# A change to a kernel

A Trainium2 kernel in raw Bass. Each change is traced through the code before it is run; then its result is given, and at the end why.

## The inputs

The reference program's inputs, by name, type and shape:

~~~text
x: float32 [3125, 256]
src: int32 [50000]
dst: int32 [50000]
edge_attr_16: float32 [50000, 16]
L0_gnn_mW1: float32 [528, 512]
L0_gnn_mb1: float32 [512]
L0_gnn_mW2: float32 [512, 256]
L0_gnn_mb2: float32 [256]
L0_gnn_uW1: float32 [512, 512]
L0_gnn_ub1: float32 [512]
L0_gnn_uW2: float32 [512, 256]
L0_gnn_ub2: float32 [256]
L1_gnn_W1: float32 [256, 256]
L1_gnn_b1: float32 [256]
L1_gnn_W2: float32 [256, 256]
L1_gnn_b2: float32 [256]
L1_gnn_W3: float32 [256, 256]
L1_gnn_b3: float32 [256]
~~~

## The kernel

This version passes the check below. Parts that the changes do not touch are left out, as marked.

~~~python
from contextlib import ExitStack
import concourse.bass as bass
from concourse import mybir
P = 128
ALU = mybir.AluOpType
ACT = mybir.ActivationFunctionType
AX = mybir.AxisListType
F32 = mybir.dt.float32
BF16 = mybir.dt.bfloat16
F16 = mybir.dt.float16
U16 = mybir.dt.uint16
F32R = mybir.dt.float32r
I32 = mybir.dt.int32
N = 3125
E = 50000
D = 256
HID = 512
EF = 16
# ... lines 19 to 27 left out
LASTC = E - FULLP * COLS
PADKEY = NW * P
WINS = NW + 1
CHK = 7
CW = 458
# ... lines 33 to 36 left out
PAIRS = E // (2 * P) + NW
NT = 2 * PAIRS
FREE = 2 * -(-E // (2 * P))
NS = -(-(-(-E // P) + NW * CHK) // 8) * 8
LT = NT + 2
BANKS = 4
HG = 5
KT = -(-NT // P)
# ... lines 45 to 50 stand in the diff
ROW = 2 + SPLITS * EF // 2
EW = SPLITS * EF
LC = 4
assert NT % LC == 0
CHUNK = 512
CHUNKS = N // CHUNK
PER = CHUNK // P
HEAVY = 4096
assert CHUNKS * CHUNK == (NW - 1) * P and E // HEAVY < P // 2 and TAIL <= P // 2
assert COLS * P >= E and COLS * P - E <= 2 * P and BLOCKS * CH == COLS and (NT - FREE) % 2 == 0 and CHK * CW >= NW * P
assert LEAD + 2 * NW + 1 < BLOCKS and BINS <= 256
# ... lines 62 to 68 left out
class Names:
# ... lines 70 to 73 left out
    def ps(self, name, shape, dt=F32):
        return self.stack.enter_context(self.nc.psum_tensor(name, shape, dt))
    def sem(self, name):
        return self.stack.enter_context(self.nc.semaphore(name))
class Chain:
    def __init__(self, eng, sem):
        self.eng, self.sem, self.n = eng, sem, 0
# ... lines 81 to 84 left out
def sort_and_embed(nc, io, dr, keep):
    TLAG = 3
    with ExitStack() as stack:
# ... lines 88 to 146 left out
        spread = late32[:, 2 * NS:2 * NS + 4 * P].rearrange("p (n q k) -> p n q k", n=2, q=2)
# ... lines 148 to 189 left out
        pT = g.ps("pT", [P, HID])
# ... lines 191 to 202 left out
        consts = g.sem("consts")
# ... lines 204 to 249 left out
        def _(sp):
# ... lines 251 to 259 left out
            def load_feat(m):
                if m >= 2:
                    sp.wait_ge(rest_ready, 2 * (m - 1))
                at = m * 2 * CH * EF
                sp.dma_start(feat[0:EVENP, m % 2, :, :].rearrange("p t f -> p (t f)"),
                             feat_rows[0:EVENP, at:at + 2 * CH * EF]).then_inc(feat_in[m % 2], 16)
                sp.dma_start(feat[EVENP:FULLP, m % 2, :, :].rearrange("p t f -> p (t f)"),
                             feat_rows[EVENP:FULLP, at:at + 2 * CH * EF]).then_inc(feat_in[m % 2], 16)
                size = 2 * CH * EF if m < LASTC // (2 * CH) else LASTC * EF - at
                if size > 0:
                    sp.dma_start(feat[FULLP:FULLP + 1, m % 2, :, :].rearrange("p t f -> p (t f)")[:, 0:size],
                                 feat_last[:, at:at + size]).then_inc(feat_in[m % 2], 16)
# ... lines 272 to 316 left out
        def _(pool):
# ... lines 318 to 325 left out
            nc.gpsimd.iota(step_i[:, :], [[1, NS]], base=0, channel_multiplier=0).then_inc(set_up, 1)
# ... lines 327 to 340 left out
        def _(act):
# ... lines 342 to 352 left out
            act.dma_start(we[:, :], io["L0_gnn_mW1"][2 * D:2 * D + EF, :]).then_inc(w_in, 16)
            act.dma_start(b1[:, :], io["L0_gnn_mb1"].rearrange("(p n) -> p n", p=1)).then_inc(w_in, 16)
            act.dma_start(uw1_h[:, :, :], io["L0_gnn_uW1"][0:D, :].rearrange("(k p) n -> p k n", p=P)).then_inc(u_in, 16)
# ... lines 356 to 359 left out
            def upper_parts(k):
# ... lines 361 to 365 left out
                nc.scalar.copy(hi3, e.unsqueeze(2).to_broadcast([P, CH, 3, EF])).then_inc(hi3_ready, 1)
# ... lines 367 to 389 left out
            for k in range(BLOCKS):
# ... lines 391 to 395 left out
                if odd == 1 and 0 <= s < NW:
# ... lines 397 to 400 left out
                    nc.scalar.copy(hT[:, s % 2, :], pT[:, 0:D]).then_inc(ht_ready, 1)
# ... lines 402 to 406 left out
                if odd == 0 and 0 <= s - 1 < NW:
                    w = s - 1
                    act.wait_ge(a_done, w + 1)
                    nc.scalar.copy(a_part(w, 0), pA[:, :]).then_inc(a_hi, 1)
                if odd == 1 and 0 <= s - 1 < NW:
# ... lines 412 to 417 left out
                    nc.scalar.copy(bst[:, w % 2, :], pB[:, :]).then_inc(b_ready, 1)
# ... lines 419 to 430 left out
        def _(dve):
# ... lines 432 to 447 left out
            for b in range(WINS):
                v.tensor_scalar(onehot_src[:, b, :], hi16[0][:, :], float(b), None, ALU.is_equal).then_inc(hist_ready, 1)
# ... lines 450 to 453 left out
            for c in range(CHK):
                v.tensor_scalar(onehot_ck[:, :, c, :], ck[:, :].rearrange("p (n j) -> p n j", j=2 * CH), float(c), None,
                                ALU.is_equal).then_inc(hist_ready, 1)
# ... lines 457 to 461 left out
            v.memset(ones[:, :], 1.0).then_inc(consts, 1)
            v.memset(X[:, CH, :, :], 0.0).then_inc(consts, 1)
# ... lines 464 to 478 left out
            for s in range(CH):
                v.scalar_tensor_tensor(out=share[:, s, :], in0=same_ck[:, :], scalar=earlier[:, s:s + 1],
                                       in1=before_ck[:, :], op0=ALU.mult, op1=ALU.add).then_inc(consts, 1)
            dve.wait_ge(consts, 2 + CH)
            def bins_of(k):
                if k >= 2:
                    dve.wait_ge(moved_on, k - 1)
                for j in range(CH):
                    v.tensor_scalar(U[:, k % 2, j, :], bin_iota[:, :], bin_f[:, k * CH + j:k * CH + j + 1], None,
                                    ALU.is_equal).then_inc(u_ready, 1)
# ... lines 489 to 509 left out
            v.tensor_copy(bin_iota[:, :], bins_i[:, :]).then_inc(consts, 1)
            v.tensor_scalar(before16[:, :], keep.iota[:, :], part[:, 0:1], None, ALU.is_gt).then_inc(consts, 1)
            dve.wait_ge(consts, 4 + CH)
            bins_of(0)
            v.tensor_scalar(upto16[:, :], keep.iota[:, :], part[:, 0:1], None, ALU.is_le).then_inc(consts, 1)
            v.tensor_copy(keep.iota16[:, :], keep.iota[:, :]).then_inc(consts, 1)
            v.tensor_scalar(keep.ident[:, :], keep.iota[:, :], part[:, 0:1], None, ALU.is_equal).then_inc(consts, 1)
            v.tensor_scalar(keep.ident16[:, :], keep.iota[:, :], part[:, 0:1], None, ALU.is_equal).then_inc(consts, 1)
            v.tensor_scalar(before_m[:, :], keep.iota[:, :], part[:, 0:1], None, ALU.is_gt).then_inc(consts, 1)
            v.tensor_copy(ck_row[:, :], ck_i[:, :, :].rearrange("p w c -> p (w c)")).then_inc(consts, 1)
            v.tensor_copy(step_f[:, :], step_i[:, :]).then_inc(consts, 1)
            dve.wait_ge(consts, 11 + CH)
# ... lines 522 to 545 left out
            def lower_parts(k):
                dve.wait_ge(mid2_ready, k + 1)
                f16 = ring16[:, k % RING, :, :]
                v.tensor_tensor(f16[:, :, 4 + 5 * EF:4 + 6 * EF], rest[:, k % 2, :, :],
                                f16[:, :, 4 + 3 * EF:4 + 4 * EF], ALU.subtract).then_inc(payload, 1)
            def targets_of(k):
# ... lines 552 to 557 left out
                for t in range(CH):
                    at = k * CH + t
# ... lines 560 to 565 left out
            def layer_norm():
# ... lines 567 to 573 left out
                v.tensor_tensor(we_part[2][:, :], we_r[:, :], we_part[1][:, :], ALU.subtract).then_inc(we_parts, 1)
# ... lines 575 to 579 left out
            LASTB = BUCKETS - 1
            HS = NS // 2
            def column(row, n, q):
                size = min(P, LASTB - n * P)
# ... lines 584 to 586 left out
            def ended_of(n):
                size = min(P, LASTB - n * P)
                link(v.tensor_scalar(ended[0:size, n, :], step_f[0:size, :], col[0:size, n, 0:1], None, ALU.is_ge))
            def spread_of(n, q):
                size = min(P, LASTB - n * P)
                link(v.tensor_scalar(spread[0:size, n, q, :], ones[0:size, :], col[0:size, n, q + 1:q + 2], None,
                                     ALU.mult))
            def tables(k):
# ... lines 595 to 645 left out
                if k == 20:
                    dve.sem_inc(tables_ready, 1)
                if k == 22:
                    dve.wait_ge(tables_done, 3)
                    link(v.tensor_scalar(keep.step_bucket[:, 0:HS], pH[0:1, 0:HS], 1.0, None, ALU.add))
                    v.tensor_copy(bucket_i[:, 0:HS], pH[0:1, 0:HS]).then_inc(tables_ready, 1)
                if k == 23:
                    dve.wait_ge(tables_done, 4)
                    link(v.tensor_scalar(keep.step_bucket[:, HS:NS], pH[0:1, 0:HS], 1.0, None, ALU.add))
                    v.tensor_copy(bucket_i[:, HS:NS], pH[0:1, 0:HS]).then_inc(tables_ready, 1)
                if 24 <= k < 26:
                    n = k - 24
                    dve.wait_ge(tables_done, 5 + n)
                    v.tensor_tensor(keep.step_tile[:, n * HS:(n + 1) * HS], pH[:, 0:HS],
                                    step_f[:, n * HS:(n + 1) * HS], ALU.add).then_inc(tables_ready, 1)
# ... lines 661 to 672 left out
            for k in range(BLOCKS):
# ... lines 674 to 689 left out
                if odd == 0 and 0 <= s - 1 < NW:
                    w = s - 1
                    dve.wait_ge(a_hi, w + 1)
                    v.tensor_tensor(a_part(w, 1), pA[:, :], a_part(w, 0).bitcast(F32), ALU.subtract).then_inc(a_lo, 1)
# ... lines 694 to 704 left out
        def _(pe):
            mm = nc.tensor.matmul
# ... lines 707 to 714 left out
            mm(sum_all, ones[0:HP, :], G[0:HP, :], start=True, stop=True).then_inc(sums_done, 1)
# ... lines 716 to 739 left out
            LASTB = BUCKETS - 1
            HS = NS // 2
            def step_row(n, q):
                for m in range(2):
                    size = min(P, LASTB - m * P)
# ... lines 745 to 747 left out
            def tables(k):
                if k == 6:
                    pe.wait_ge(tables_ready, 1)
                    mm(pH[:, 0:PAIRS], ones[0:NW - 1, :], ended_w, start=True, stop=True).then_inc(tables_done, 1)
# ... lines 752 to 774 left out
            for k in range(BLOCKS):
                if k == 0:
                    pe.wait_ge(base_copied, 1)
                    pe.wait_ge(consts, 4 + CH)
                    before(0)
                    pe.wait_ge(consts, 5 + CH)
                if k == 2:
                    pe.wait_ge(consts, 11 + CH)
# ... lines 783 to 821 left out
def edge_mlp(nc, io, dr, keep):
    with ExitStack() as stack:
# ... lines 824 to 826 left out
        GRP = 4
# ... lines 828 to 839 left out
        turned = g.sb("turned", [P, 2, 2 * P], F32R)
# ... lines 841 to 845 left out
        ub2 = g.sb("ub2", [P, D])
        iota_i = g.sb("iota_cw_i", [P, CW], I32)
        ends_after = g.sb("ends_after", [P, NW])
        pair_m = g.sb("pair_m", [P, KP])
        col_f = brow[:, 0:2, :].rearrange("p s n -> p (s n)")[:, 0:2 * NT].rearrange("p (q t) -> p q t", q=2)
        cols_i = keep.cols[:, :, :].rearrange("p t w -> p (t w)").bitcast(I32).rearrange("p (t w) -> p t w", w=2)
        pT32 = [g.ps(f"pTurn{n}", [P, HID]) for n in range(2)]
        pT = [t[:, :].bitcast(BF16) for t in pT32]
        pE = [g.ps(f"pEdge{n}", [P, 2 * HID]) for n in range(2)]
        pN = [g.ps(f"pNode{n}", [P, HID]) for n in range(2)]
        cols_copied = g.sem("cols_copied")
        rows_in = [g.sem(f"rows_in{n}") for n in range(LCS)]
        b_in = [g.sem(f"b_in{n}") for n in range(BR)]
        oh_ready = g.sem("oh_ready2")
# ... lines 860 to 862 left out
        pre_ready = g.sem("pre_ready")
# ... lines 864 to 869 left out
        ub_added = g.sem("ub_added")
        ids_ready = g.sem("ids_ready")
# ... lines 872 to 877 stand in the diff
        @block.sync
        def _(sp):
            for m in range(QUADS):
                if m >= LCS:
                    sp.wait_ge(pre_ready, 2 * (m - LCS + 1))
# ... lines 883 to 887 left out
            sp.wait_ge(edge_done, PAIRS)
            sp.dma_start(keep.mw2, io["L0_gnn_mW2"].rearrange("(k p) n -> p k n", p=P)).then_inc(keep.w_in, 16)
            for half in range(2):
                sp.dma_start(keep.uw1[:, 2 * half:2 * half + 2, :],
                             io["L0_gnn_uW1"][D:2 * D, half * D:(half + 1) * D].rearrange("(k p) n -> p k n", p=P)
# ... lines 893 to 898 left out
        def _(pool):
            nc.gpsimd.iota(iota_i[:, :], [[1, CW]], base=0, channel_multiplier=0).then_inc(ids_ready, 1)
            for t in range(NT):
# ... lines 902 to 905 left out
                if t >= BR:
                    pool.wait_ge(pre_ready, (t - BR) // 2 + 1)
# ... lines 908 to 918 left out
            pool.wait_ge(pre_ready, (NT - BR) // 2 + 1)
            nc.gpsimd.tensor_copy(col_f[:, 0, :], keep.cols[:, :, 0]).then_inc(col_ready, 1)
            nc.gpsimd.tensor_copy(col_f[:, 1, :], cols_i[:, :, 1]).then_inc(col_ready, 1)
        @block.tensor
        def _(pe):
            mm = nc.tensor.matmul
            at = blocks_of(nc, pe, keep.pair_at, 0, GRP)
# ... lines 926 to 937 left out
            def edge(p):
                pe.wait_ge(turn_copied, p + 1)
                if p >= 2:
                    pe.wait_ge(pre_ready, p - 1)
                for n in range(2):
                    to = pE[p % 2][:, n * HID:(n + 1) * HID]
                    mm(to, turned_e[:, p % 2, n * P:(n + 1) * P], keep.we[:, :], start=True, stop=False)
                    for k in range(2):
                        last = mm(to, turned[:, p % 2, n * P:(n + 1) * P],
                                  keep.A[:, 2 * HID + k * HID:][:, bass.ds(at[p], HID)], start=False, stop=(k == 1))
                last.then_inc(edge_done, 1)
            def node(p):
# ... lines 950 to 953 left out
                mm(pN[p % 2][:, :], oh[:, q % OHQ, j, :].bitcast(F32), whole[:, p % WHOLE, :], start=True, stop=False)
                pe.wait_ge(upper_ready, p + 1)
                mm(pN[p % 2][:, :], oh[:, q % OHQ, j + 1, :], upper[:, p % SPLIT, :], start=False, stop=False)
# ... lines 957 to 976 stand in the diff
                    turn(i)
                if 0 <= i - 1 < PAIRS:
                    edge(i - 1)
# ... lines 980 to 986 stand in the diff
        def _(act):
            for i in range(PAIRS + 2):
                if i < PAIRS:
# ... lines 990 to 992 left out
                    nc.scalar.activation(turned[:, i % 2, :], pT[i % 2][:, 0:2 * P], ACT.Copy,
                                         accum_out=keep.pair_deg[:, i:i + 1])
                    nc.scalar.copy(turned_e[:, i % 2, :], pT[i % 2][0:EW, 2 * P:4 * P]).then_inc(turn_copied, 1)
                p = i - 2
                if p >= 0:
                    act.wait_ge(pre_ready, p + 1)
# ... lines 999 to 1002 left out
                    if p >= SPLIT:
                        act.wait_ge(node_done, p - SPLIT + 1)
# ... lines 1005 to 1021 stand in the diff
            v.memset(keep.sums[:, 0:HID], 0.0).then_inc(sums_ready, 1)
            at = {}
            def one_hots(q):
# ... lines 1025 to 1027 left out
                v.tensor_tensor(oh[:, q % OHQ, :, :], keep.iota[:, :].unsqueeze(1).to_broadcast([P, LC, P]),
                                rows[:, q % LCS, :, 0].unsqueeze(2).to_broadcast([P, LC, P]), ALU.is_equal
                                ).then_inc(oh_ready, 1)
            def add_target(p):
# ... lines 1032 to 1039 left out
                v.tensor_tensor(pre[:, p % 2, :], pE[p % 2][:, :],
                                brow[:, at_row:at_row + 2, :].rearrange("p t n -> p (t n)"), ALU.add
                                ).then_inc(pre_ready, 1)
# ... lines 1043 to 1059 left out
            def constants():
                link = keep.link
                for m in range(KT):
                    v.tensor_scalar(keep.part_m[:, m:m + 1], keep.part[:, :], float(m * P), None, ALU.add
                                    ).then_inc(consts, 1)
                link(v.memset(keep.fresh[:, :], 0.0))
                v.tensor_copy(keep.fresh[:, CW:CW + P], keep.ident16[:, :]).then_inc(consts, 1)
                for m in range(KP):
# ... lines 1068 to 1070 left out
                    link(v.tensor_copy(keep.pair_w[:, m, 0:1], ends_after[:, 0:1]))
                    link(v.tensor_tensor(keep.pair_w[:, m, 1:NW], ends_after[:, 1:NW], ends_after[:, 0:NW - 1],
                                         ALU.subtract))
# ... lines 1074 to 1082 stand in the diff
                    one_hots(i // 2 + 1)
                if 0 <= i - 1 < PAIRS:
                    add_target(i - 1)
                if 0 <= i - 2 < PAIRS:
                    lower_part(i - 2)
                if 0 <= i - 4 < PAIRS:
                    add_pair(i - 4)
                if i == 0:
# ... lines 1091 to 1102 stand in the diff
        g = Names(nc, stack)
        SLOTS, OUTS = 8, 4
        GRP = 4
# ... lines 1106 to 1109 left out
        turned, fresh, iota_cw, pair_w, degT = keep.turned, keep.fresh, keep.iota_cw, keep.pair_w, keep.degT
        src_s = g.sb("src_s", [P, NS])
        dst_s = g.sb("dst_s", [P, NS])
        src_oh = g.sb("src_oh", [P, SLOTS, P], BF16)
        dst_oh = g.sb("dst_oh", [P, SLOTS, CW], BF16)
        rows = g.sb("c_rows", [P, OUTS, CW], U16)
        mb2 = g.sb("mb2", [P, D])
        late_u = g.sb("late_u", [P, 8, 2, D])
        low, mw2, uw1, uw2 = keep.low, keep.mw2, keep.uw1, keep.uw2
        agg, aggT = low[:, 16, D:2 * D], low[:, 17, D:2 * D]
        sT, uT = keep.spans[:, 0:HID], keep.spans[:, HID:2 * HID]
        stats = g.sb("stats3", [P, NW, 6])
        mv = g.sb("mv3", [P, NW, 2])
        std = g.sb("std3", [P, NW])
        pC = g.ps("pC", [P, BANKS * HID])
        bank = [pC[:, n * HID:(n + 1) * HID] for n in range(BANKS)]
        pS = g.ps("pS3", [P, HID])
# ... lines 1127 to 1134 stand in the diff
        dst_ready = g.sem("dst_ready")
        allowed = g.sem("allowed")
        step_done = g.sem("step_done")
# ... lines 1138 to 1140 left out
        deg_read = g.sem("deg_read")
# ... lines 1142 to 1155 left out
        def first_step(i, u):
            return min(NS, (i * UNITS + u) * NS // (TURNS * UNITS))
        def known_u(w):
            if w < 12:
                return low[:, 2 * w:2 * w + 2, 0:D]
            if w < 14:
                return low[:, 2 * w - 12:2 * w - 10, D:2 * D]
            if w < 17:
                return low[:, 2 * w - 10:2 * w - 8, D:2 * D]
            return late_u[:, w - 17, :, :]
        def with_loops(b):
            at = min(max(CW + (b % CHK) * CW - (b // CHK) * P, 0), CW + P)
            return fresh[:, at:at + CW]
# ... lines 1169 to 1176 stand in the diff
                    pool.wait_ge(step_done, s - SLOTS + 2)
                nc.gpsimd.tensor_scalar(src_oh[:, s % SLOTS, :], keep.iota16[:, :], src_s[:, s:s + 1], None,
                                        ALU.is_equal).then_inc(src_ready, 1)
        @block.vector
# ... lines 1181 to 1192 stand in the diff
                if s % SHARE == 0:
                    v.tensor_scalar(src_oh[:, s % SLOTS, :], keep.iota16[:, :], src_s[:, s:s + 1], None,
                                    ALU.is_equal).then_inc(src_own, 1)
                v.tensor_scalar(dst_oh[:, s % SLOTS, :], iota_cw[:, :], dst_s[:, s:s + 1], None, ALU.is_equal
                                ).then_inc(dst_ready, 1)
            made = 0
            for i in range(TURNS):
                for u in range(UNITS):
                    upto = min(NS, first_step(i, u) + AHEAD)
# ... lines 1202 to 1204 left out
                    if u == 0 and i < NW:
                        dve.wait_ge(st_done, i + 1)
                        if i >= 1:
# ... lines 1208 to 1215 stand in the diff
                        r = keep.resid[:, w, :]
                        v.tensor_tensor(r, r, pX[:, 0:D], ALU.add).then_inc(x_ready, 1)
                        dve.wait_ge(x_ready, w + 1)
                        v.bn_stats(stats[:, w, :], r).then_inc(stat_ready, 1)
                    if u == 4 and i < NW:
# ... lines 1221 to 1223 left out
                        else:
                            dve.wait_ge(deg_read, 1)
                            dve.wait_ge(w_in, 16 * 5)
                        v.scalar_tensor_tensor(out=agg[:, :], in0=mb2[:, :], scalar=keep.deg_src[:, i:i + 1],
                                               in1=pG[:, 0:D], op0=ALU.mult, op1=ALU.add).then_inc(agg_ready, 1)
                    if u == 7 and i < NW:
# ... lines 1230 to 1232 left out
                        v.tensor_copy(aggT[:, :], pG[:, D:2 * D]).then_inc(at_ready, 1)
# ... lines 1234 to 1254 left out
        def _(sp):
            sp.dma_start(mb2[:, :], io["L0_gnn_mb2"].partition_broadcast(P)).then_inc(w_in, 16)
            later = EARLY_U
            for s0 in range(0, NS, GRP):
                _, bucket = nc.values_load_multi_w_load_instructions(
                    keep.step_bucket[0:1, s0:s0 + GRP], engines=[sp.engine], min_val=1, max_val=BUCKETS)
                for j in range(GRP):
                    sp.wait_ge(zeroed, bucket[j])
# ... lines 1263 to 1290 stand in the diff
                    _, got = nc.values_load_multi_w_load_instructions(
                        keep.step_bank[0:1, s:s + GRP], engines=[pe.engine], min_val=0, max_val=(BANKS - 1) * HID,
                        skip_runtime_bounds_check_because="the low bits of a bucket's number, times a bank's size")
                    at.update(enumerate(got))
# ... lines 1295 to 1300 left out
                mm(pC[:, bass.ds(at[s % GRP], CW)], src_oh[:, s % SLOTS, :], dst_oh[:, s % SLOTS, :], start=False,
                   stop=False, skip_group_check=True).then_inc(step_done, 1)
            def message(i, half):
# ... lines 1304 to 1310 left out
                for k in range(2 * half, 2 * half + 2):
                    last = mm(pG[:, 0:D], sT[:, k * P:(k + 1) * P], mw2[:, k, :], start=(k == 0), stop=(k == 3))
                if half == 1:
                    last.then_inc(agg_done, 1)
            def hidden(w, m):
                if m == 0:
# ... lines 1317 to 1322 stand in the diff
                if m == 3:
                    last.then_inc(u_done, 1)
            def update(w, half):
                if half == 0:
                    pe.wait_ge(u_ready, w + 1)
# ... lines 1328 to 1334 stand in the diff
                    last.then_inc(x_done, 1)
            for i in range(TURNS):
                for u in range(UNITS):
                    if u == 0 and i < NW:
                        if i >= 1:
                            pe.wait_ge(st_ready, i)
                        for k in range(4):
# ... lines 1342 to 1347 stand in the diff
                        message(i, u - 3)
                    if u == 7 and i < NW:
                        pe.wait_ge(agg_ready, i + 1)
                        for k in range(2):
                            last = nc.tensor.transpose(pG[:, D + k * P:D + (k + 1) * P], agg[:, k * P:(k + 1) * P],
                                                       keep.ident[:, :])
                        last.then_inc(at_done, 1)
                    if 5 <= u <= 8 and 0 <= i - 1 < NW:
                        hidden(i - 1, u - 5)
                    for s in range(first_step(i, u), first_step(i, u + 1)):
# ... lines 1358 to 1370 stand in the diff
                end = act.value_load(keep.ends[0:1, b:b + 1], min_val=0, max_val=NS)
                act.wait_ge(step_done, end + 1)
# ... lines 1373 to 1375 left out
                nc.scalar.copy(rows[:, b % OUTS, :], bank[b % BANKS][:, 0:CW]).then_inc(copied, 1)
                act.wait_ge(copied, b + 1)
                if b + BANKS < BUCKETS:
                    nc.scalar.copy(bank[b % BANKS][:, 0:CW], with_loops(b + BANKS)).then_inc(zeroed, 1)
                act.dma_start(out[:, w, c * CW:(c + 1) * CW], rows[:, b % OUTS, :]).then_inc(c_out[b % OUTS], 16)
# ... lines 1381 to 1384 left out
def graph_layers(nc, io, dr, keep, out):
    with ExitStack() as stack:
# ... lines 1387 to 1391 left out
        PART = N // PARTS
# ... lines 1393 to 1398 left out
        rounded = g.sb("rounded", [P, PART], F32R)
# ... lines 1400 to 1445 left out
        tail_turned = g.sem("tail_turned")
        tail_copied = g.sem("tail_copied")
# ... lines 1448 to 1454 stand in the diff
            return (k * CHUNKS + c) * LASTW + win
        def window_after(k, c, j):
# ... lines 1457 to 1469 left out
        def _(sp):
# ... lines 1471 to 1488 left out
            for win in ORDER:
                sp.wait_ge(sum_used, turn_of(L - 1, win) + 1)
                n = rows_in(win)
                sp.dma_start(out[win * P:win * P + n, :], keep.resid[0:n, win, :]).then_inc(stored, 16)
            sp.wait_ge(stored, 16 * NW)
        @block.gpsimd
        def _(pool):
            pool.wait_ge(rank_used, 1)
            for win in range(NW):
                nc.gpsimd.tensor_scalar(pick[:, win, :], keep.iota[:, :], slot[:, win:win + 1], heavy[:, win:win + 1],
                                        ALU.is_equal, ALU.mult).then_inc(pick_ready, 1)
# ... lines 1500 to 1508 left out
        def _(dve):
# ... lines 1510 to 1534 left out
            def last_part(q):
                at = slice(q * PART, (q + 1) * PART)
# ... lines 1537 to 1541 left out
                v.scalar_tensor_tensor(out=F_last[:, at], in0=rounded[:, :].bitcast(F32), scalar=upper_half[:, 0:1],
                                       in1=last_rows[:, at], op0=ALU.mult, op1=ALU.add).then_inc(last_ready, 1)
# ... lines 1544 to 1559 left out
            def sum_tail(k):
# ... lines 1561 to 1564 left out
                v.tensor_tensor(z_tail[:, :], from_[0:TAIL, 0:D], z_low[:, :], ALU.add).then_inc(sum_ready, 1)
            def with_bias(k, win):
# ... lines 1567 to 1570 left out
                if k < L - 1:
                    if i >= 2:
                        dve.wait_ge(h_ready, NW + i - 1)
                    to, add = tmp[0:n, i % 2, :], bias[0:n, k, :]
                else:
                    dve.wait_ge(b3_added, win + 1)
                    to = add = keep.resid[0:n, win, :]
# ... lines 1578 to 1606 left out
        def _(act):
# ... lines 1608 to 1628 left out
            def read_chunk(k, c):
# ... lines 1630 to 1634 left out
                for half in range(2):
                    nc.scalar.copy(zT[:, m % 2, half, :], pO[m % 2][half][:, :]).then_inc(z_ready, 1)
            def read_tail(k):
# ... lines 1638 to 1641 left out
                nc.scalar.copy(z_low[:, :], from_[0:TAIL, D:2 * D]).then_inc(low_ready, 1)
# ... lines 1643 to 1685 left out
        def _(pe):
            mm = nc.tensor.matmul
            def heavy_ranks():
                pe.wait_ge(heavy_ready, 1)
                mm(pO[1][0][:, 0:NW], keep.before_m[:, :], heavy[:, :], start=True, stop=True)
                mm(pO[1][0][:, 32:32 + NW], keep.ones[:, :], heavy[:, :], start=True, stop=True).then_inc(picks_done, 1)
# ... lines 1692 to 1732 left out
            def tail(k):
# ... lines 1734 to 1739 left out
                to = pL if k == 0 else pP
# ... lines 1741 to 1750 left out
            def project(k, win):
# ... lines 1752 to 1760 left out
                for half in range(2):
                    if win == LASTW:
                        left = zT_tail[:, half, :]
                    else:
                        at = (win % PER) * P
# ... lines 1766 to 1791 left out
def build(nc, io, out):
    dr, keep = Store(), Store()
# ... lines 1794 to 1799 stand in the diff
        dr.C = nc.dram_tensor("C_rows", [P * NW, CHK * CW], U16).ap()
        keep.resid = g.sb("resid", [P, NW, D])
        keep.iota = g.sb("iota", [P, P])
        keep.iota16 = g.sb("iota16", [P, P], BF16)
        keep.ident = g.sb("ident", [P, P])
        keep.ident16 = g.sb("ident16", [P, P], BF16)
        keep.part = g.sb("part", [P, 1])
        keep.before_m = g.sb("before_m", [P, P])
        keep.ones = g.sb("ones", [P, P])
        keep.dis = g.sb("dis", [P, NW])
        keep.deg_src = g.sb("deg_src", [P, NW])
        keep.rstd = g.sb("rstd_k", [P, NW])
        keep.nmr = g.sb("nmr_k", [P, NW])
        keep.ends = g.sb("ends", [1, BUCKETS], I32)
        with ExitStack() as inner:
# ... lines 1815 to 1819 left out
            keep.pair_at = k.sb("pair_at", [1, PAIRS], I32)
            keep.going_on = k.sb("going_on", [P, PAIRS])
# ... lines 1822 to 1827 left out
            with ExitStack() as parts:
                below = Names(nc, parts)
                below.sb("below", [P, 33 * HID])
                keep.rounded = below.sb("rounded_lists", [P, (2 * WINS - 33) * HID], F32R)
            with ExitStack() as high:
                more = Names(nc, high)
                keep.sums = more.sb("sums", [P, WINS * 2 * HID])
                keep.cols = more.sb("cols", [P, NT, 2])
                keep.pair_deg = more.sb("pair_deg", [P, PAIRS])
                keep.fresh = more.sb("fresh", [P, 2 * CW + P], BF16)
                keep.iota_cw = more.sb("iota_cw", [P, CW], F16)
                keep.pair_w = more.sb("pair_w", [P, KP, NW])
                keep.part_m = more.sb("part_m", [P, KT])
                keep.w_in = more.sem("w_in3")
                keep.h_in = [more.sem(f"h_in3_{n}") for n in range(2)]
                keep.low = keep.sums[:, 0:NW * 2 * HID].rearrange("p (w n) -> p w n", w=NW)[:, :, HID:2 * HID]
                keep.mw2, keep.uw2 = keep.low[:, 0:4, D:2 * D], keep.low[:, 4:8, D:2 * D]
                keep.uw1 = keep.low[:, 8:12, D:2 * D]
                keep.spans = keep.sums[:, NW * 2 * HID:WINS * 2 * HID]
                keep.turned = keep.rounded[:, 17 * HID:19 * HID].rearrange("p (q m k) -> p q m k", q=2, m=KT)
                keep.degT = keep.low[:, NW - 1, 0:KP * P].rearrange("p (m k) -> p m k", m=KP)
                keep.chosen = lambda m, n: keep.rounded[:, (4 * m + 2 * n) * HID:][:, 0:HS]
                edge_mlp(nc, io, dr, keep)
                build_and_update(nc, io, dr, keep)
        graph_layers(nc, io, dr, keep, out)
_INS = ["x", "src", "dst", "edge_attr_16", "L0_gnn_mW1", "L0_gnn_mb1", "L0_gnn_mW2", "L0_gnn_mb2", "L0_gnn_uW1",
# ... lines 1854 to 1870 left out
~~~

## The check

Each version is built for the chip and then run in the instruction-level simulator with its race detector on. The run must end, and the outputs must be finite and agree with the reference within bounds. A version can fail by a data race, a semaphore race, a deadlock, NaN or inf, wrong values, a read of memory that it has not written, or a refusal by the build. The simulator fills memory that was never written with NaN and refuses most reads of bytes that still belong to an earlier tile.

## Change 1, to the kernel above

~~~diff
--- before.py
+++ after.py
@@ -45,6 +45,8 @@
 KP = -(-PAIRS // P)
 HS = NS // 2
 EARLY_U = 4
+FIRST_KT = -(-HS // P)
+assert FIRST_KT <= KT
 RING = 4
 LEAD = 4
 SPLITS = 6
@@ -872,6 +874,9 @@
         col_ready = g.sem("col_ready")
         lists_done = g.sem("lists_done")
         lists_copied = g.sem("lists_copied")
+        degrees_done = g.sem("degrees_done")
+        degrees_copied = g.sem("degrees_copied")
+        first_gathered = g.sem("first_gathered")
         consts = g.sem("consts_e")
         chosen_ready = g.sem("chosen_ready")
         block = stack.enter_context(nc.Block(no_gpsimd_drain=True))
@@ -957,20 +962,36 @@
                 pe.wait_ge(lower_ready, p + 1)
                 mm(pN[p % 2][:, :], oh[:, q % OHQ, j + 1, :], lower[:, p % SPLIT, :], start=False, stop=True
                    ).then_inc(node_done, 1)
-            def turn_lists():
+            def turn_degrees():
                 pe.wait_ge(turn_copied, PAIRS)
-                pe.wait_ge(col_ready, 2)
-                for q in range(2):
-                    for m in range(KT):
-                        size = min(P, NT - m * P)
-                        nc.tensor.transpose(pT32[q][0:size, m * P:(m + 1) * P], col_f[:, q, m * P:m * P + size],
-                                            keep.ident[:, :])
-                pe.wait_ge(pre_ready, PAIRS - 1)
                 for m in range(KP):
                     size = min(P, PAIRS - m * P)
-                    last = nc.tensor.transpose(pE[0][0:size, m * P:(m + 1) * P], keep.pair_deg[:, m * P:m * P + size],
+                    last = nc.tensor.transpose(pT32[0][0:size, m * P:(m + 1) * P], keep.pair_deg[:, m * P:m * P + size],
                                                keep.ident[:, :])
+                last.then_inc(degrees_done, 1)
+            def turn_lists():
+                pe.wait_ge(col_ready, 2)
+                pe.wait_ge(pre_ready, PAIRS)
+                for m in range(KT):
+                    for q in range(2):
+                        size = min(P, NT - m * P)
+                        at = q * HID + m * P
+                        last = nc.tensor.transpose(pE[1][0:size, at:at + P], col_f[:, q, m * P:m * P + size],
+                                                   keep.ident[:, :])
                 last.then_inc(lists_done, 1)
+            def open_banks():
+                pe.wait_ge(degrees_copied, KP)
+                pe.wait_ge(consts, KT + 2)
+                for to in (pT32[0][:, 0:CW], pT32[1][:, 0:CW], pE[0][:, 0:CW], pE[0][:, HID:HID + CW]):
+                    mm(to, keep.fresh[:, 0:P], keep.fresh[:, 0:CW], start=True, stop=True)
+            def gather_first():
+                pe.wait_ge(lists_copied, 4)
+                pe.wait_ge(chosen_ready, FIRST_KT)
+                for q in range(2):
+                    for m in range(FIRST_KT):
+                        last = mm(pE[1][:, q * HID:q * HID + HS], keep.turned[:, q, m, :], keep.chosen(m, 0),
+                                  start=(m == 0), stop=(m == FIRST_KT - 1))
+                last.then_inc(first_gathered, 1)
             pe.wait_ge(sums_ready, 1)
             for i in range(PAIRS + 3):
                 if i < PAIRS:
@@ -980,7 +1001,12 @@
                 if 0 <= i - 3 < PAIRS:
                     node(i - 3)
                 if i == PAIRS:
+                    turn_degrees()
+                if i == PAIRS + 1:
                     turn_lists()
+                if i == PAIRS + 2:
+                    open_banks()
+                    gather_first()
                 if i % GRP == 0 and 0 < i < PAIRS:
                     at.update(blocks_of(nc, pe, keep.pair_at, i, min(GRP, PAIRS - i)))
         @block.scalar
@@ -1005,17 +1031,19 @@
                     nc.scalar.activation(upper[:, p % SPLIT, :], pre[:, p % 2, HID:2 * HID], ACT.Relu
                                          ).then_inc(upper_ready, 1)
             act.wait_ge(edge_done, PAIRS)
-            act.wait_ge(lists_done, 1)
-            for q in range(2):
-                full, size = KT - 1, NT - (KT - 1) * P
-                nc.scalar.copy(keep.turned[:, q, 0:full, :], pT32[q][:, 0:full * P].rearrange("p (m k) -> p m k", m=full)
-                               ).then_inc(lists_copied, 1)
-                nc.scalar.copy(keep.turned[0:size, q, full, :], pT32[q][0:size, full * P:KT * P]
-                               ).then_inc(lists_copied, 1)
+            act.wait_ge(degrees_done, 1)
             for m in range(KP):
                 size = min(P, PAIRS - m * P)
-                nc.scalar.copy(keep.degT[0:size, m, :], pE[0][0:size, m * P:(m + 1) * P]).then_inc(lists_copied, 1)
-            act.wait_ge(lists_copied, 4 + KP)
+                nc.scalar.copy(keep.degT[0:size, m, :], pT32[0][0:size, m * P:(m + 1) * P]).then_inc(degrees_copied, 1)
+            act.wait_ge(lists_done, 1)
+            full, size = KT - 1, NT - (KT - 1) * P
+            for q in range(2):
+                nc.scalar.copy(keep.turned[:, q, 0:full, :],
+                               pE[1][:, q * HID:q * HID + full * P].rearrange("p (m k) -> p m k", m=full)
+                               ).then_inc(lists_copied, 1)
+                nc.scalar.copy(keep.turned[0:size, q, full, :], pE[1][0:size, q * HID + full * P:q * HID + KT * P]
+                               ).then_inc(lists_copied, 1)
+            act.wait_ge(lists_copied, 4)
         @block.vector
         def _(dve):
             v = nc.vector
@@ -1074,9 +1102,8 @@
                 dve.wait_ge(ids_ready, 1)
                 v.tensor_copy(keep.iota_cw[:, :], iota_i[:, :]).then_inc(consts, 1)
             def choose(m):
-                for n in range(2):
-                    v.tensor_scalar(keep.chosen(m, n), keep.step_tile[:, n * HS:(n + 1) * HS], keep.part_m[:, m:m + 1],
-                                    None, ALU.is_equal).then_inc(chosen_ready, 1)
+                v.tensor_scalar(keep.chosen(m, 0), keep.step_tile[:, 0:HS], keep.part_m[:, m:m + 1], None,
+                                ALU.is_equal).then_inc(chosen_ready, 1)
             one_hots(0)
             for i in range(PAIRS + 5):
                 if i % 2 == 0 and i // 2 + 1 < QUADS:
@@ -1091,12 +1118,9 @@
                     constants()
                 if i == PAIRS + 1:
                     dve.wait_ge(consts, KT + 2)
-                    choose(0)
-                    choose(1)
-                if i == PAIRS + 2:
-                    choose(2)
-                    choose(3)
-            dve.wait_ge(chosen_ready, 2 * KT)
+                    for m in range(FIRST_KT):
+                        choose(m)
+            dve.wait_ge(chosen_ready, FIRST_KT)
             dve.wait_ge(sums_ready, PAIRS + 1)
 def build_and_update(nc, io, dr, keep):
     with ExitStack() as stack:
@@ -1127,8 +1151,8 @@
         pU = g.ps("pU3", [P, HID])
         pX = g.ps("pX3", [P, HID])
         pG = g.ps("pG3", [P, HID])
-        lists = [pS, pU, pG, pX]
         gathered = g.sem("gathered")
+        chosen_ready = g.sem("chosen_second")
         steps_ready = g.sem("steps_ready")
         src_ready = g.sem("src_ready")
         src_own = g.sem("src_own")
@@ -1169,8 +1193,10 @@
         block = stack.enter_context(nc.Block(no_gpsimd_drain=True))
         @block.gpsimd
         def _(pool):
-            pool.wait_ge(steps_ready, 3)
+            pool.wait_ge(steps_ready, 2)
             for s in range(NS):
+                if s == HS:
+                    pool.wait_ge(steps_ready, 4)
                 if s % SHARE == 0:
                     continue
                 if s >= SLOTS:
@@ -1181,12 +1207,8 @@
         def _(dve):
             v = nc.vector
             link = keep.link
-            dve.wait_ge(gathered, 1)
-            for n in range(2):
-                at = slice(n * HS, (n + 1) * HS)
-                v.tensor_tensor(dst_s[:, at], lists[2 + n][:, 0:HS], keep.step_at[:, at], ALU.subtract
-                                ).then_inc(steps_ready, 1)
-            dve.wait_ge(steps_ready, 3)
+            v.tensor_tensor(dst_s[:, 0:HS], pU[:, 0:HS], keep.step_at[:, 0:HS], ALU.subtract).then_inc(steps_ready, 1)
+            dve.wait_ge(steps_ready, 2)
             def one_hots(s):
                 if s >= SLOTS:
                     dve.wait_ge(step_done, s - SLOTS + 2)
@@ -1208,8 +1230,18 @@
                             dve.wait_ge(agg_done, i)
                         v.tensor_copy(sT[:, :], pS[:, :]).then_inc(st_ready, 1)
                     if u == 1 and i == 0:
-                        dve.wait_ge(gathered, 2)
+                        dve.wait_ge(gathered, 1)
                         v.tensor_copy(keep.deg_src[:, :], pX[:, 0:NW]).then_inc(deg_read, 1)
+                    if u == 2 and i == 0:
+                        for m in range(KT):
+                            v.tensor_scalar(keep.chosen(m, 1), keep.step_tile[:, HS:NS], keep.part_m[:, m:m + 1], None,
+                                            ALU.is_equal).then_inc(chosen_ready, 1)
+                    if u == 8 and i == 0:
+                        dve.wait_ge(gathered, 3)
+                        v.tensor_copy(src_s[:, HS:NS], pU[:, 0:HS]).then_inc(steps_ready, 1)
+                        v.tensor_tensor(dst_s[:, HS:NS], pX[:, HID - HS:HID], keep.step_at[:, HS:NS], ALU.subtract
+                                        ).then_inc(steps_ready, 1)
+                        dve.wait_ge(steps_ready, 4)
                     if u == 2 and 0 <= i - 2 < NW:
                         w = i - 2
                         dve.wait_ge(x_done, w + 1)
@@ -1263,28 +1295,27 @@
                     sp.sem_inc(allowed, 1)
                 if later < NW:
                     if later == 8:
-                        sp.wait_ge(gathered, 1)
+                        sp.wait_ge(gathered, 3)
                     sp.dma_start(known_u(later), dr.U[later, :, :].rearrange("p (b n) -> p b n", b=2)
                                  ).then_inc(h_in[0 if later < HG else 1], 16)
                     later += 1
         @block.tensor
         def _(pe):
             mm = nc.tensor.matmul
-            for n in range(BANKS):
-                last = mm(bank[n][:, 0:CW], fresh[:, 0:P], fresh[:, 0:CW], start=True, stop=True)
-            last.then_inc(step_done, 1)
-            for q in range(2):
-                for n in range(2):
-                    for m in range(KT):
-                        size = min(P, NT - m * P)
-                        last = mm(lists[2 * q + n][:, 0:HS], turned[0:size, q, m, :], keep.chosen(m, n)[0:size, :],
-                                  start=(m == 0), stop=(m == KT - 1))
-            last.then_inc(gathered, 1)
-            pe.wait_ge(steps_ready, 3)
+            pe.sem_inc(step_done, 1)
             for m in range(KP):
                 size = min(P, PAIRS - m * P)
                 last = mm(pX[:, 0:NW], degT[0:size, m, :], pair_w[0:size, m, :], start=(m == 0), stop=(m == KP - 1))
             last.then_inc(gathered, 1)
+            pe.wait_ge(steps_ready, 2)
+            def gather_second(q):
+                if q == 0:
+                    pe.wait_ge(chosen_ready, KT)
+                for m in range(KT):
+                    size = min(P, NT - m * P)
+                    last = mm(pU[:, 0:HS] if q == 0 else pX[:, HID - HS:HID], turned[0:size, q, m, :],
+                              keep.chosen(m, 1)[0:size, :], start=(m == 0), stop=(m == KT - 1))
+                last.then_inc(gathered, 1)
             at = {}
             def build_step(s):
                 if s % GRP == 0:
@@ -1317,6 +1348,8 @@
                     pe.wait_ge(at_ready, w + 1)
                     if w >= 1:
                         pe.wait_ge(u_ready, w)
+                    else:
+                        pe.wait_ge(steps_ready, 4)
                 for k in range(2):
                     last = mm(pU[:, m * P:(m + 1) * P], uw1[:, 2 * (m // 2) + k, (m % 2) * P:(m % 2 + 1) * P],
                               aggT[:, k * P:(k + 1) * P], start=(k == 0), stop=(k == 1))
@@ -1328,7 +1361,7 @@
                     if w >= 1:
                         pe.wait_ge(x_ready, w)
                     else:
-                        pe.wait_ge(deg_read, 1)
+                        pe.wait_ge(steps_ready, 4)
                 for k in range(2 * half, 2 * half + 2):
                     last = mm(pX[:, 0:D], uT[:, k * P:(k + 1) * P], uw2[:, k, :], start=(k == 0), stop=(k == 3))
                 if half == 1:
@@ -1342,6 +1375,8 @@
                             last = nc.tensor.transpose(pS[:, k * P:(k + 1) * P],
                                                        keep.sums[:, 2 * i * HID + k * P:2 * i * HID + (k + 1) * P], keep.ident[:, :])
                         last.then_inc(st_done, 1)
+                    if i == 0 and 5 <= u <= 6:
+                        gather_second(u - 5)
                     if 1 <= u <= 2 and 0 <= i - 2 < NW:
                         update(i - 2, u - 1)
                     if 3 <= u <= 4 and i < NW:
@@ -1358,13 +1393,9 @@
                         build_step(s)
         @block.scalar
         def _(act):
-            act.wait_ge(step_done, 1)
+            nc.scalar.copy(src_s[:, 0:HS], pS[:, 0:HS]).then_inc(steps_ready, 1)
             for b in range(BANKS):
                 nc.scalar.copy(bank[b][:, 0:CW], with_loops(b)).then_inc(zeroed, 1)
-            act.wait_ge(gathered, 1)
-            for n in range(2):
-                last = nc.scalar.copy(src_s[:, n * HS:(n + 1) * HS], lists[n][:, 0:HS])
-            last.then_inc(steps_ready, 1)
             out = dr.C.rearrange("(p w) n -> p w n", w=NW)
             for b in range(BUCKETS):
                 w, c = divmod(b, CHK)
@@ -1448,7 +1479,7 @@
         out_done = g.sem("out_done")
         sum_used = g.sem("sum_used")
         b3_added = g.sem("b3_added")
-        stored = g.sem("stored")
+        stored = keep.stored
         def turn_of(k, win):
             return k * NW + ORDER.index(win)
         def tile_no(k, c, win):
@@ -1794,6 +1825,7 @@
     with ExitStack() as stack:
         g = Names(nc, stack)
         keep.own = g.sem("dve_own")
+        keep.stored = g.sem("stored")
         dr.src_list = nc.dram_tensor("src_list", [P, LT, ROW], F32).ap()
         dr.U = nc.dram_tensor("U_parts", [NW, P, HID], F32).ap()
         dr.B = nc.dram_tensor("B_rows", [NPAD, HID], F32).ap()
~~~

### Trace

1. Hunks in order.
 - Constants: FIRST_KT is added.
 - edge_mlp semaphores: degrees_done, degrees_copied, first_gathered.
 - Edge PE: turn_degrees into pT32[0], turn_lists into pE[1], open_banks on four banks, gather_first into pE[1]; new calls at i = PAIRS, PAIRS+1, PAIRS+2.
 - Edge ACT: degree copies come first, then list copies out of pE[1].
 - Edge DVE: choose makes only half 0, for FIRST_KT values of m.
 - build_and_update: `lists` goes, and a second chosen_ready semaphore comes.
 - Pool: waits for steps_ready 2, then 4 at s == HS.
 - DVE: dst_s first half from pU; the second chosen set at u == 2; second-half reads at u == 8.
 - sp: waits for gathered 3.
 - PE: banks and first gather leave, gather_second runs at i == 0, u = 5 and 6, on pU and pX.
 - ACT: src_s first half from pS.
 - `stored` moves to keep.

2. Sizes. NW = 25, PAIRS = 195 + 25 = 220, NT = 440, KT = 4, KP = 2. NS = 568 (391 + 175 = 566, rounded up to 8), HS = 284, FIRST_KT = 3.

3. Do the PSUM names line up between the phases? In edge_mlp, pTurn0 and pTurn1 are banks 0 and 1, pEdge0 is 2 and 3, pEdge1 is 4 and 5, pNode is 6 and 7. In build_and_update, pC is 0 to 3, pS 4, pU 5, pX 6, pG 7. gather_first puts q = 0 in pE[1][:, 0:284], which is pS, and q = 1 at column 512, which is pU. ACT reads pS and DVE reads pU, so each finds its list. open_banks covers banks 0 to 3, the four of pC.

4. Is pE[1] free for turn_lists? Pair 219 uses pE[1], and `pe.wait_ge(pre_ready, PAIRS)` follows its last read. For pE[0], pair 218 is covered by the same wait. pT32[0] is free after turn_copied 220, and again after `degrees_copied, KP` = 2.

5. Can the edge tail deadlock? DVE reaches add_target(219) at i = 220 after add_pair(216), whose node(216) PE issued at i = 219. Then PE turn_lists at 221 passes. DVE makes lower_part(219) before its three choose calls; PE node(219) at i = 222 has its inputs before gather_first waits for chosen_ready 3. ACT ends its upper parts, then copies degrees and lists. No cycle appears in the printed waits.

6. Are three K-tiles enough for steps 0 to 283? They cover tiles 0 to 383. The tile number of a step exceeds the step number at most through odd tiles skipped at window ends, about 25, so about 309. The table code is partly left out; on this estimate the range suffices. Rows of turned for m = 0 to 2 are full 128-row tiles written by ACT.

7. Counts in the second phase. steps_ready gets 1 from ACT and 1 from DVE, then 2 more from DVE after it has waited for 2. Waits 2 and 4 are unambiguous. gathered: degrees 1, gather_second 2 and 3. chosen_second reaches 4 at DVE u == 2, before DVE needs anything of PE u = 5. hidden(0) and update(0) wait for 4 before overwriting pU and pX. The degree columns pX[:, 0:25] are read by DVE before the chosen increments that PE waits for, and DVE is a strict FIFO, so the q = 1 matmul does not meet that read.

8. Where do the late operands live? `below` takes 33*HID, then rounded takes 19*HID; that stack closes and sums of 52*HID opens at the same place. So rounded block j is sums block 33 + j. chosen(m, 1) is j = 4m + 2, sums blocks 35, 39, 43, 47, that is low windows 17, 19, 21, 23, columns 0:284. aggT is low window 17, columns 256:512, overlapping chosen(0, 1) by 28 columns. Is aggT written before gather_second ends? It is written at u == 7 after at_done, which PE raises after u = 6. That is ordered. known_u(8) takes low 16 and 17, and sp waits for gathered 3 first. agg in low 16 touches only chosen(0, 0), already used.

9. The same map for turned. `keep.turned = keep.rounded[:, 17 * HID:19 * HID]` is sums blocks 50 and 51. `keep.spans = keep.sums[:, NW * 2 * HID:WINS * 2 * HID]` is also blocks 50 and 51. `sT, uT = keep.spans[:, 0:HID], keep.spans[:, HID:2 * HID]`. turned[:, 0] has 4*128 = 512 columns, so it is exactly sT, and turned[:, 1] is exactly uT. Does anything write sT before gather_second(0)? At i = 0, u = 0 PE transposes window 0 into pS, raising st_done to 1; DVE passes `dve.wait_ge(st_done, i + 1)` and runs `v.tensor_copy(sT[:, :], pS[:, :])`. Only at i = 0, u = 5 does PE run `turned[0:size, q, m, :]` with q = 0. The old code finished all four gathers before the turns began; the new code reads after the overwrite.

10. Is that a race? The sT write is before the second chosen tensor_scalar calls in DVE order, and PE waits for chosen_ready 4. The write therefore always precedes the read, and no schedule saves the list. The ACT writes of turned lie in the earlier block. The bytes are finite, window 0's transposed sums.

11. Consequence: unless the simulator refuses this read, pU[:, 0:284] holds sums of feature values instead of source columns. At u == 8 `src_s[:, HS:NS]` takes them. For s from 284 to 567, `ALU.is_equal` against iota16 almost never matches, so src_oh is nearly all zero and these steps add nothing to the C banks. About half of the edge counts vanish from dr.C, and the outputs after the graph layers differ strongly but stay finite. q = 1 is intact: uT is first written for window 0 after hidden(0), which waits for steps_ready 4.

12. Remaining places. `pe.sem_inc(step_done, 1)` replaces the old bank opener's increment, and the opening itself moved to the previous block. `stored` only changes owner. pool's wait at s = 284 needs DVE u == 8 of turn 0, long before step 284 is needed, so it does not hang. Whether a builder rule objects to F32R reads of bytes last written as F32 is something the Trainium skill does not say.

13. Weighing: the overwrite of turned[:, 0] by sT is certain and ordered, so neither race nor hang precedes it. The forecast is finite wrong values, with a smaller chance that a memory or dtype check speaks first.

Verdict before the run: it gives wrong values (chance of passing: 5 in 100).

### Result

The version read memory that it had not written, or went out of bounds.

~~~text
RuntimeError: Attempt to read data for psum tensor pS3 (id: 13) accessed memory that's potentially conflicting with
  - pEdge1 (line 77, 
~~~

## Trying a fix

The message, cut after "(line 77,", says that a read of `pS3` met bytes still owned by `pEdge1`; 77 is likely the allocating line in `ps`. The change moves the first gather to `gather_first`, which writes `pE[1]`; the next block allocates `pS3` and `pU3` over the same banks and runs `nc.scalar.copy(src_s[:, 0:HS], pS[:, 0:HS])` without writing them. Equal addresses, step 3's ground, are not enough in the simulator: for most reads, data handed over needs one tensor for writer and reader. The four opened banks pass to `pC`, which ACT writes before any read; both go into the `high` stack. `first_gathered` has no waiter; PE gets one. The fault of step 9 is mended too: `turned` moves to columns 384:512 of rounded blocks 4 to 18, even ones, because `sT` takes block 17 first.

~~~diff
--- before.py
+++ after.py
@@ -852,7 +852,7 @@
         col_f = brow[:, 0:2, :].rearrange("p s n -> p (s n)")[:, 0:2 * NT].rearrange("p (q t) -> p q t", q=2)
         cols_i = keep.cols[:, :, :].rearrange("p t w -> p (t w)").bitcast(I32).rearrange("p (t w) -> p t w", w=2)
-        pT32 = [g.ps(f"pTurn{n}", [P, HID]) for n in range(2)]
-        pT = [t[:, :].bitcast(BF16) for t in pT32]
-        pE = [g.ps(f"pEdge{n}", [P, 2 * HID]) for n in range(2)]
+        pT32 = [keep.pC[:, n * HID:(n + 1) * HID] for n in range(2)]
+        pT = [keep.pC[:, :].bitcast(BF16)[:, 2 * n * HID:2 * (n + 1) * HID] for n in range(2)]
+        pE = [keep.pC[:, 2 * HID:4 * HID], keep.pSU]
         pN = [g.ps(f"pNode{n}", [P, HID]) for n in range(2)]
         cols_copied = g.sem("cols_copied")
@@ -993,4 +993,5 @@
                                   start=(m == 0), stop=(m == FIRST_KT - 1))
                 last.then_inc(first_gathered, 1)
+                pe.wait_ge(first_gathered, 1)
             pe.wait_ge(sums_ready, 1)
             for i in range(PAIRS + 3):
@@ -1146,8 +1147,8 @@
         mv = g.sb("mv3", [P, NW, 2])
         std = g.sb("std3", [P, NW])
-        pC = g.ps("pC", [P, BANKS * HID])
+        pC = keep.pC
         bank = [pC[:, n * HID:(n + 1) * HID] for n in range(BANKS)]
-        pS = g.ps("pS3", [P, HID])
-        pU = g.ps("pU3", [P, HID])
+        pS = keep.pSU[:, 0:HID]
+        pU = keep.pSU[:, HID:2 * HID]
         pX = g.ps("pX3", [P, HID])
         pG = g.ps("pG3", [P, HID])
@@ -1864,4 +1865,6 @@
             with ExitStack() as high:
                 more = Names(nc, high)
+                keep.pC = more.ps("pC", [P, BANKS * HID])
+                keep.pSU = more.ps("pSU", [P, 2 * HID])
                 keep.sums = more.sb("sums", [P, WINS * 2 * HID])
                 keep.cols = more.sb("cols", [P, NT, 2])
@@ -1877,5 +1880,6 @@
                 keep.uw1 = keep.low[:, 8:12, D:2 * D]
                 keep.spans = keep.sums[:, NW * 2 * HID:WINS * 2 * HID]
-                keep.turned = keep.rounded[:, 17 * HID:19 * HID].rearrange("p (q m k) -> p q m k", q=2, m=KT)
+                keep.turned = keep.rounded[:, 3 * HID:19 * HID].rearrange("p (q m b k) -> p q m b k", q=2, m=KT,
+                                                                          b=2 * HID // P)[:, :, :, 2 * HID // P - 1, :]
                 keep.degT = keep.low[:, NW - 1, 0:KP * P].rearrange("p (m k) -> p m k", m=KP)
                 keep.chosen = lambda m, n: keep.rounded[:, (4 * m + 2 * n) * HID:][:, 0:HS]
~~~

Writer and reader now name the same PSUM tensors, six banks plus two in each block, eight in all. The list chunks avoid `chosen` in columns 0:284, `degT` in 0:256 and `sT`; the last chunk lies in `uT`, written only after `hidden(0)` has waited. New risks are the bitcast slice, the five-part view, and left-out lines that might use those columns or the old tensors otherwise. The printed orders make a pass more likely than not. Chance of passing: 72 in 100.

The patched version stopped with an error in the simulator.

~~~text
RuntimeError: Attempt to update semaphore #158 b3_added but uncleared and last updated by tables_ready
~~~

### A second try, on top of the first

The first try's fault is gone: no read of `pEdge1` bytes is reported. A fault that it hid now shows: #158 is updated as `b3_added`, the name in `graph_layers`, while its last update came under `tables_ready`, the name in `sort_and_embed`, with no clear between. The printed lines only take numbers by `g.sem` and release them with each stack. Likely the allocator hands released numbers out again only after the unused ones. The change adds four semaphores, `degrees_done`, `degrees_copied`, `first_gathered` and `chosen_second`; moving `stored` saves none, and `b3_added`, now last in its row, meets a used number. A repair has to return the total to its old value. All four can share counters whose increments come in order from one engine: `lists_done` 1 to 3, `lists_copied` KP then KP + 4, `deg_read` 1 then 1 + KT.

~~~diff
--- before.py
+++ after.py
@@ -875,7 +875,4 @@
         lists_done = g.sem("lists_done")
         lists_copied = g.sem("lists_copied")
-        degrees_done = g.sem("degrees_done")
-        degrees_copied = g.sem("degrees_copied")
-        first_gathered = g.sem("first_gathered")
         consts = g.sem("consts_e")
         chosen_ready = g.sem("chosen_ready")
@@ -969,5 +966,5 @@
                     last = nc.tensor.transpose(pT32[0][0:size, m * P:(m + 1) * P], keep.pair_deg[:, m * P:m * P + size],
                                                keep.ident[:, :])
-                last.then_inc(degrees_done, 1)
+                last.then_inc(lists_done, 1)
             def turn_lists():
                 pe.wait_ge(col_ready, 2)
@@ -981,10 +978,10 @@
                 last.then_inc(lists_done, 1)
             def open_banks():
-                pe.wait_ge(degrees_copied, KP)
+                pe.wait_ge(lists_copied, KP)
                 pe.wait_ge(consts, KT + 2)
                 for to in (pT32[0][:, 0:CW], pT32[1][:, 0:CW], pE[0][:, 0:CW], pE[0][:, HID:HID + CW]):
                     mm(to, keep.fresh[:, 0:P], keep.fresh[:, 0:CW], start=True, stop=True)
             def gather_first():
-                pe.wait_ge(lists_copied, 4)
+                pe.wait_ge(lists_copied, 4 + KP)
                 pe.wait_ge(chosen_ready, FIRST_KT)
                 for q in range(2):
@@ -992,6 +989,6 @@
                         last = mm(pE[1][:, q * HID:q * HID + HS], keep.turned[:, q, m, :], keep.chosen(m, 0),
                                   start=(m == 0), stop=(m == FIRST_KT - 1))
-                last.then_inc(first_gathered, 1)
-                pe.wait_ge(first_gathered, 1)
+                last.then_inc(lists_done, 1)
+                pe.wait_ge(lists_done, 3)
             pe.wait_ge(sums_ready, 1)
             for i in range(PAIRS + 3):
@@ -1033,9 +1030,9 @@
                                          ).then_inc(upper_ready, 1)
             act.wait_ge(edge_done, PAIRS)
-            act.wait_ge(degrees_done, 1)
+            act.wait_ge(lists_done, 1)
             for m in range(KP):
                 size = min(P, PAIRS - m * P)
-                nc.scalar.copy(keep.degT[0:size, m, :], pT32[0][0:size, m * P:(m + 1) * P]).then_inc(degrees_copied, 1)
-            act.wait_ge(lists_done, 1)
+                nc.scalar.copy(keep.degT[0:size, m, :], pT32[0][0:size, m * P:(m + 1) * P]).then_inc(lists_copied, 1)
+            act.wait_ge(lists_done, 2)
             full, size = KT - 1, NT - (KT - 1) * P
             for q in range(2):
@@ -1045,5 +1042,5 @@
                 nc.scalar.copy(keep.turned[0:size, q, full, :], pE[1][0:size, q * HID + full * P:q * HID + KT * P]
                                ).then_inc(lists_copied, 1)
-            act.wait_ge(lists_copied, 4)
+            act.wait_ge(lists_copied, 4 + KP)
         @block.vector
         def _(dve):
@@ -1154,5 +1151,4 @@
         pG = g.ps("pG3", [P, HID])
         gathered = g.sem("gathered")
-        chosen_ready = g.sem("chosen_second")
         steps_ready = g.sem("steps_ready")
         src_ready = g.sem("src_ready")
@@ -1237,5 +1233,5 @@
                         for m in range(KT):
                             v.tensor_scalar(keep.chosen(m, 1), keep.step_tile[:, HS:NS], keep.part_m[:, m:m + 1], None,
-                                            ALU.is_equal).then_inc(chosen_ready, 1)
+                                            ALU.is_equal).then_inc(deg_read, 1)
                     if u == 8 and i == 0:
                         dve.wait_ge(gathered, 3)
@@ -1312,5 +1308,5 @@
             def gather_second(q):
                 if q == 0:
-                    pe.wait_ge(chosen_ready, KT)
+                    pe.wait_ge(deg_read, 1 + KT)
                 for m in range(KT):
                     size = min(P, NT - m * P)
~~~

The semaphore total returns to that of the passing kernel, so the last names should again get unused numbers. ACT waits for `lists_done` 1 and 2, PE for 3; the wait of DVE for `deg_read` 1 stays safe, since the four later increments follow the first on DVE. The risk left is that numbers are handed out otherwise than assumed, with `stored` now early, or that values fail, as the message does not show how far the run came. Chance of passing: 77 in 100.

The patched version passed the check.

The pass confirms both patches together; the patched version was not run on a chip. They cure the refused read, the overwritten list and the reused semaphore, and give up no part of the change. That the allocator hands out unused numbers first is a guess at left-out code, which the pass fits but does not prove. The second try says that a repair has to return the total to its old value. That is one way which passed, not the only one: the message faults a reuse without a clear. No run tested the move of `turned` or the new PE wait alone.

## Why change 1 failed

The check text decides: most reads of bytes that still belong to an earlier tile are refused. Before the change, `build_and_update` filled its own `lists` and ACT waited for `gathered`. By the printed bank arithmetic a chip would find the columns in banks 4 and 5, given that the block end orders the phases; the overwrite of step 9 would still harm it. A semaphore number last updated under one name may not be updated under a new name while it is uncleared.

The trace in hindsight. Step 3 went wrong. It closed with "each finds its list", assuming that equal addresses suffice. The two `g.ps` allocations and the absence of any `pS` write before ACT's first copy were printed. Step 13 gave a memory check only a small chance.

Step 12 says that `stored` only changes owner, and no step counts the four added semaphores against the number available. The second run stopped at a semaphore number used again without a clear. That the total was the reason is only likely, since the allocator is not printed.

Steps 9 and 10 describe a further fault, which holds on a recount; no run showed it alone. In the patched version the q = 0 chunks lie in columns 384:512 of low windows 18 to 21. Those of q = 1 lie in windows 22 to 24 and in the same columns of `uT`, which likely is first written from the result of `hidden(0)`, after the second gather.

Step 6 rested on an estimate, not a proof. Step 5 has a slip in order: at i = 220 `add_target(i - 1)` comes before `add_pair(i - 4)`, so `add_target(219)` follows `add_pair(215)`, not `add_pair(216)`; its finding of no cycle does not depend on this.

To carry over. When a change moves a producer into an earlier phase, check that writer and first reader use the same allocated tensor, not merely the same bank. Then check that every operand moved to a later read survives the writes now ahead of it, and count the semaphores that the change adds across all phases.
